# A change to a kernel

A Trainium2 kernel in raw Bass. Each change is traced through the code before it is run; then its result is given, and at the end why.

## The inputs

The reference program's inputs, by name, type and shape:

~~~text
x: float32 [16, 256, 512]
ctx_1024: float32 [16, 256, 256]
mask_BxS2_bf1: bool [16, 256]
L0_xattn_Wq: float32 [512, 2048]
L0_xattn_Wk: float32 [256, 1024]
L0_xattn_Wv: float32 [256, 1024]
L0_xattn_Wo: float32 [2048, 512]
L0_ffn_gate_w: float32 [32, 512]
L0_ffn_gate_bias: float32 [32]
L0_ffn_w1: float32 [32, 512, 256]
L0_ffn_w2: float32 [32, 256, 512]
L0_ffn_w3: float32 [32, 512, 256]
L0_ffn_shared_gate: float32 [512, 512]
L0_ffn_shared_up: float32 [512, 512]
L0_ffn_shared_down: float32 [512, 512]
~~~

## The kernel

This version passes the check below. Parts that the changes do not touch are left out, as marked.

~~~python
from contextlib import ExitStack
import numpy as np
import concourse.bass as bass
import concourse.mybir as mybir
F32, F16, U32, U8 = mybir.dt.float32, mybir.dt.float16, mybir.dt.uint32, mybir.dt.uint8
ALU = mybir.AluOpType
ACT = mybir.ActivationFunctionType
AX = mybir.AxisListType
P = 128
B, T, D = 16, 256, 512
S, DC = 256, 256
HEADS, KV, HD = 16, 8, 128
PAIR = HEADS // KV
E, TOPK, GROUPS, TOPG = 32, 4, 4, 2
F, FS = 256, 512
ROUTE_SCALE = 2.0
CAP = 2 * (2 * 256 * TOPK // E)
N = B * T
EPG = E // GROUPS
TB, SB, KD, KC, FB, FSB = T // P, S // P, D // P, DC // P, F // P, FS // P
TURNS = B * KV
assert CAP == P
W_S = 64.0
X_S = 64.0
C_S = 16.0
V_S = 16.0
P_S = 1024.0
HS_S = 64.0
HE_S = 16.0
MASKED = 1e30
LN_EPS = 1e-5
SCORE_SCALE = 1.0 / float(np.sqrt(np.float32(HD)))
# ... lines 33 to 35 left out
class Queue:
    def __init__(self):
        self.steps, self.seen = [], {}
    def wait(self, *marks):
        for mark in marks:
            if mark is None:
                continue
            signal, value = mark
            if self.seen.get(id(signal), 0) < value:
                self.seen[id(signal)] = value
                self.steps.append(lambda eng, h=signal.handle, v=value: eng.wait_ge(h, v))
    def do(self, build, signal=None, by=1):
        if signal is None:
            self.steps.append(build)
            return None
        self.steps.append(lambda eng, h=signal.handle: build(eng).then_inc(h, by))
        signal.value += by
        return (signal, signal.value)
# ... lines 54 to 61 left out
def build(nc, x, ctx_t, mask, mask_cols, wq, wk, wv, wo, gate_t, gate_bias, w1, w2, w3,
          shared_gate, shared_up, shared_down, out):
    stack = ExitStack()
    with stack:
        def sbuf(name, shape, dt=F32):
            return stack.enter_context(nc.sbuf_tensor(name, [P] + list(shape), dt))
# ... lines 68 to 72 left out
        def signal(name):
            return Signal(stack.enter_context(nc.semaphore(name)))
        xn2_rows = nc.dram_tensor("xn2_rows", (N + CAP, D), F32, kind="Internal").ap()
        slot_table = nc.dram_tensor("slot_table", (CAP * E, 2), U32, kind="Internal").ap()
# ... lines 77 to 89 left out
        CHUNK = 2048
        weight_in = [sbuf(f"weight_in{n}", [CHUNK]) for n in range(2)]
        x_in = [sbuf(f"x_in{n}", [TB, D]) for n in range(2)]
        normed = sbuf("normed", [TB, D])
        xn_t = [split(f"xn_t{n}", [KD, T]) for n in range(2)]
# ... lines 95 to 110 left out
        mean_var = sbuf("mean_var", [TB, 2])
        var_eps = sbuf("var_eps", [TB])
        rstd = sbuf("rstd", [TB])
        minus_half = sbuf("minus_half", [TB])
        x1 = sbuf("x1", [TB, D])
        xn2 = sbuf("xn2", [TB, D])
        xn2_t = split("xn2_t", [KD, T])
# ... lines 118 to 123 left out
        score = sbuf("score", [TB, E])
# ... lines 125 to 133 left out
        chosen = sbuf("chosen", [TB, TOPK])
# ... lines 135 to 137 left out
        weight = sbuf("weight", [TB, TOPK])
# ... lines 139 to 144 left out
        position = sbuf("position", [TB, E])
        my_position = sbuf("my_position", [TB, TOPK])
# ... lines 147 to 150 left out
        blank = sbuf("blank", [E, 2], U32)
        EW = KD * 2 * F + FB * D
        AHEAD = 3
# ... lines 154 to 163 left out
        def bank(name):
            return stack.enter_context(nc.psum_tensor(name, [P, 512], F32))
# ... lines 166 to 170 left out
        bank_free = {}
# ... lines 172 to 178 left out
        dve_stats, pool_rstd, dve_normed = signal("dve_stats"), signal("pool_rstd"), signal("dve_normed")
        dve_residual, act_fn, dve_glu = signal("dve_residual"), signal("act_fn"), signal("dve_glu")
# ... lines 181 to 192 left out
        mark = {}
        def load(signal_, dst, src, *after):
            sync.wait(*after)
            return sync.do(lambda e: e.dma_start(dst, src), signal_, 16)
        def product(dst, a, b, first, last):
            pe.do(lambda e: e.matmul(dst, a.hi, b.hi, start=first, stop=False))
            pe.do(lambda e: e.matmul(dst, a.hi, b.lo, start=False, stop=False))
            final = lambda e: e.matmul(dst, a.lo, b.hi, start=False, stop=last)
            return final
        def products(dst, pairs, sig=None, first=True, last=True):
            for n, (a, b) in enumerate(pairs):
                final = product(dst, a, b, first and n == 0, last and n == len(pairs) - 1)
                end = n == len(pairs) - 1
                m = pe.do(final, sig if end else None)
            return m
        def split_psum(src, dst, scale, ready, vector_scale=None):
            s = scale if vector_scale is None else vector_scale
            act.wait(ready)
            hi = act.do(lambda e: e.activation(dst.hi, src, ACT.Copy, scale=s), act_hi)
            dve.wait(hi)
            return dve.do(lambda e: e.scalar_tensor_tensor(dst.lo, src, s, dst.hi, ALU.mult, ALU.subtract), dve_lo)
        def split_sbuf(src, dst, scale, ready, free=None):
            pool.wait(ready, free)
            hi = pool.do(lambda e: e.tensor_scalar(dst.hi, src, scale, 1.0, ALU.mult, ALU.mult), pool_hi)
            dve.wait(ready, free, hi)
            return dve.do(lambda e: e.scalar_tensor_tensor(dst.lo, src, scale, dst.hi, ALU.mult, ALU.subtract), dve_lo)
        def constants():
            pool.do(lambda e: e.memset(ident[:, :], 0.0), consts)
            pool.do(lambda e: e.memset(earlier[:, :], 1.0), consts)
            pool.do(lambda e: e.memset(lower[:, :, :], 1.0), consts)
            pool.do(lambda e: e.memset(xn2[:, 0, :], 0.0), consts)
            pool.do(lambda e: e.memset(blank[:, :, 1], 0), consts)
            m = pool.do(lambda e: e.memset(minus_half[:, :], -0.5), consts)
            pool.wait(m)
# ... lines 227 to 234 left out
            pool.do(lambda e: e.iota(expert_no[:, :], pattern=[[1, E]], base=0, channel_multiplier=0,
                                     allow_small_or_imprecise_dtypes=True), consts)
            m = pool.do(lambda e: e.iota(blank[:, :, 0], pattern=[[0, E]], base=N, channel_multiplier=1), consts)
            mark["consts"] = m
            for q in (pool, dve, pe, act):
# ... lines 240 to 248 left out
        def blank_rows():
            load(out_blank, slot_table.rearrange("(p e) c -> p (e c)", e=E), blank[:, :, :].rearrange("p e c -> p (e c)"),
                 mark["consts"])
            load(out_blank, xn2_rows[N:N + CAP, :], xn2[:, 0, :])
            load(out_blank, out[N:N + CAP, :], xn2[:, 0, :])
            mark["blank"] = (out_blank, out_blank.value)
        weight_jobs = []
        def weight_job(name, dst, src, rows, cols):
            weight_jobs.append((name, dst, src, rows, cols))
        def rows_of(w):
            return w.rearrange("(k p) n -> p k n", p=P)
        def plan_weights():
            weight_job("wk", wk_s, rows_of(wk), KC, KV * HD)
            weight_job(("wq", 0), wq_s[:, :, 0:512], rows_of(wq)[:, :, 0:512], KD, 512)
            weight_job("wv", wv_s, rows_of(wv), KC, KV * HD)
            for c in range(4):
                if c:
                    weight_job(("wq", c), wq_s[:, :, c * 512:(c + 1) * 512], rows_of(wq)[:, :, c * 512:(c + 1) * 512], KD, 512)
                weight_job(("wo", c), wo_s[:, 4 * c:4 * c + 4, :], rows_of(wo)[:, 4 * c:4 * c + 4, :], 4, D)
            weight_job("gate", gate_s, rows_of(gate_t), KD, E)
            weight_job("sg", sg_s, rows_of(shared_gate), KD, FS)
            weight_job("su", su_s, rows_of(shared_up), KD, FS)
            weight_job("sd", sd_s, rows_of(shared_down), FSB, D)
        loaded, prepared = [0], [0]
        def load_weight():
            if loaded[0] == len(weight_jobs):
                return
            n = loaded[0]
            name, dst, src, rows, cols = weight_jobs[n]
            buf = weight_in[n % 2][:, 0:rows * cols].rearrange("p (k n) -> p k n", k=rows)
            mark["in", name] = load(in_weight[n % 2], buf, src, mark.get(("weight_free", n % 2)))
            loaded[0] += 1
        def prepare_weight():
            if prepared[0] == len(weight_jobs):
                return
            n = prepared[0]
            name, dst, src, rows, cols = weight_jobs[n]
            buf = weight_in[n % 2][:, 0:rows * cols].rearrange("p (k n) -> p k n", k=rows)
            mark[name] = mark["weight_free", n % 2] = split_sbuf(buf, dst, W_S, mark["in", name])
            prepared[0] += 1
            load_weight()
        def load_x(b):
            mark["x", b] = load(in_x[b % 2], x_in[b % 2][:, :, :],
                                x[b * T:(b + 1) * T, :].rearrange("(t p) d -> p t d", p=P), mark.get(("x1", b - 2)))
        def load_ctx(b):
            mark["ctx_in", b] = load(in_ctx, ctx_in[:, :, :], ctx_t[:, b * S:(b + 1) * S].rearrange("(k p) s -> p k s", p=P),
                                     mark.get(("ctx", b - 1)))
        def prepare_ctx(b):
            mark["ctx", b] = split_sbuf(ctx_in[:, :, :], ctx_s[b % 2], C_S, mark["ctx_in", b],
                                        mark.get(("key_pe", (b - 1) * KV - 1)))
        def load_mask(b):
            mark["mask_in", b] = load(in_mask, mask_in[:, :], mask[b:b + 1, :].broadcast_to([P, S]),
                                      mark.get(("mask", b - 1)))
        def prepare_mask(b):
            pool.wait(mark["mask_in", b], mark.get(("max", (b - 1) * KV - 1)))
            mark["mask", b] = pool.do(lambda e: e.tensor_scalar(mask_add[b % 2][:, :], mask_in[:, :], -1.0, MASKED,
                                                                ALU.add, ALU.mult), pool_mask)
        def layer_norm(src, dst, ready, free):
            dve.wait(ready, mark.get("rstd"))
            for t in range(TB):
                m = dve.do(lambda e, t=t: e.bn_stats(stats[:, t, :], src[:, t, :]), dve_stats)
            dve.wait(m)
            for t in range(TB):
                m = dve.do(lambda e, t=t: e.bn_aggr(mean_var[:, t, :], stats[:, t, :]), dve_stats)
            pool.wait(m, mark.get("normed_last"))
            m = pool.do(lambda e: e.tensor_scalar(var_eps[:, :], mean_var[:, :, 1], LN_EPS, 1.0, ALU.add, ALU.mult), pool_rstd)
            pool.wait(m)
            m = mark["rstd"] = pool.do(lambda e: e.tensor_tensor(rstd[:, :], var_eps[:, :], minus_half[:, :], ALU.pow), pool_rstd)
            def apply():
                dve.wait(m, *free)
                for t in range(TB):
                    r = dve.do(lambda e, t=t: e.tensor_scalar(dst[:, t, :], src[:, t, :], mean_var[:, t, 0:1], rstd[:, t:t + 1],
                                                              ALU.subtract, ALU.mult), dve_normed)
                mark["normed_last"] = r
                return r
            return apply
        def transpose_rows(src, dst, t, ready, free, scale):
            dstb = ps_fill[1]
            pe.wait(ready, bank_free.get("fill1"))
            for k in range(KD):
                m = pe.do(lambda e, k=k: e.transpose(dstb[:, k * P:(k + 1) * P], src[:, t, k * P:(k + 1) * P], ident[:, :]),
                          pe_fill if k == KD - 1 else None)
            act.wait(*free)
            r = split_psum(dstb[:, :].rearrange("p (k t) -> p k t", k=KD), dst[:, :, t * P:(t + 1) * P], scale, m)
            bank_free["fill1"] = r
            return r
        def query(i, h):
            b, g = divmod(i, KV)
            pe.wait(mark["xn_t", b], mark["wq", g // 2], bank_free.get("query"))
            n = (g * PAIR + h) * HD
            m = products(ps_query[:, h * T:(h + 1) * T],
                         [(wq_s[:, k, n:n + HD], xn_t[b % 2][:, k, :]) for k in range(KD)],
                         pe_query if h == PAIR - 1 else None)
            if h < PAIR - 1:
                return
            act.wait(mark.get(("score_pe", i - 1)))
            mark["query_pe", i] = m
            mark["query", i] = bank_free["query"] = split_psum(ps_query[:, :], q_t, 1.0 / (W_S * X_S), m)
        def key(i):
            b, g = divmod(i, KV)
            pe.wait(mark["ctx", b], mark["wk"], bank_free.get("fill0"))
            m = products(ps_fill[0][:, 0:S], [(wk_s[:, k, g * HD:(g + 1) * HD], ctx_s[b % 2][:, k, :]) for k in range(KC)], pe_key)
            mark["key_pe", i] = m
            act.wait(mark.get(("score_pe", i - 1)))
            mark["key", i] = bank_free["fill0"] = split_psum(ps_fill[0][:, 0:S], k_t, 1.0 / (W_S * C_S), m)
        def value(b, half, s):
            cols = slice(half * 512, (half + 1) * 512)
            pe.wait(mark["ctx", b], mark["wv"], bank_free.get("fill1"))
            m = products(ps_fill[1][:, :], [(ctx_s[b % 2][:, k, s * P:(s + 1) * P], wv_s[:, k, cols]) for k in range(KC)], pe_fill)
            act.wait(mark.get(("head_pe", (b - 1) * KV - 1)))
            n = b * SB + s
            mark["value", b, half, s] = bank_free["fill1"] = split_psum(
                ps_fill[1][:, :], v_s[b % 2][:, s, cols], None, m, vector_scale=value_scale[:, n:n + 1])
        def scores(i):
            pe.wait(mark["query", i], mark["key", i], bank_free.get("score"))
            for h in range(PAIR):
                for t in range(TB):
                    c = h * T + t * P
                    m = products(ps_score[h][:, t * S:(t + 1) * S], [(q_t[:, c:c + P], k_t)],
                                 pe_score if t == TB - 1 else None)
                mark["score_pe", i, h] = m
            mark["score_pe", i] = m
        def softmax_exp(i):
            b = i // KV
            dve.wait(mark["mask", b], mark.get(("trans_pe", i - 1)))
            for c in range(PAIR * TB):
                h, t = divmod(c, TB)
                dve.wait(mark["score_pe", i, h])
                m = dve.do(lambda e, c=c, h=h, t=t: e.tensor_tensor_reduce(
                    out=probs[:, c, :], in0=ps_score[h][:, t * S:(t + 1) * S], in1=mask_add[b % 2][:, :],
                    scale=-SCORE_SCALE, scalar=3e38, op0=ALU.add, op1=ALU.min, accum_out=neg_max[:, c:c + 1]), dve_max)
                act.wait(m)
                a = act.do(lambda e, c=c: e.activation(probs[:, c, :], probs[:, c, :], ACT.Exp, bias=neg_max[:, c:c + 1],
                                                       scale=-1.0, accum_out=prob_sum[:, c:c + 1]), act_exp)
            mark["max", i] = bank_free["score"] = m
            mark["exp", i] = a
        def softmax_norm(i):
            dve.wait(mark["exp", i], mark.get(("norm", i - 1)))
            r = dve.do(lambda e: e.reciprocal(prob_inv[:, :], prob_sum[:, :]), dve_inv)
            pool.wait(r)
            for c in range(PAIR * TB):
                m = pool.do(lambda e, c=c: e.tensor_scalar(probs[:, c, :], probs[:, c, :], prob_inv[:, c:c + 1], P_S,
                                                           ALU.mult, ALU.mult), pool_norm)
            mark["norm", i] = m
        def transpose_probs(i):
            pe.wait(mark["norm", i], bank_free.get("fill0"), bank_free.get("fill1"))
            ms = []
            for s in range(SB):
                for c in range(PAIR * TB):
                    m = pe.do(lambda e, s=s, c=c: e.transpose(ps_fill[s][:, c * P:(c + 1) * P], probs[:, c, s * P:(s + 1) * P],
                                                              ident[:, :]), pe_trans if c == PAIR * TB - 1 else None)
                ms.append(m)
            mark["trans_pe", i] = ms[-1]
            act.wait(mark.get(("head_pe", i - 1)))
            for s in range(SB):
                mark["probs", i] = bank_free[f"fill{s}"] = split_psum(ps_fill[s][:, :], p_t[:, s, :], 1.0, ms[s])
        def attend(i):
            b, g = divmod(i, KV)
            pe.wait(mark["probs", i], mark["value", b, g // 4, 0], mark["value", b, g // 4, 1], bank_free.get("head"))
            m = products(ps_head[:, :], [(v_s[b % 2][:, s, g * HD:(g + 1) * HD], p_t[:, s, :]) for s in range(SB)], pe_head)
            mark["head_pe", i] = m
            act.wait(mark.get(("out_pe", i - 1)))
            mark["head", i] = bank_free["head"] = split_psum(ps_head[:, :], o_t, 1.0 / P_S, m)
        def project(i):
            b, g = divmod(i, KV)
            pe.wait(mark["head", i], mark["wo", g // 2], bank_free.get("out") if g == 0 else None)
            for t in range(TB):
                m = products(ps_out[t][:, :], [(o_t[:, h * T + t * P:h * T + (t + 1) * P], wo_s[:, g * PAIR + h, :])
                                               for h in range(PAIR)],
                             pe_out if t == TB - 1 else None, first=g == 0, last=g == KV - 1)
            mark["out_pe", i] = m
        def residual(b):
            dve.wait(mark["out_pe", b * KV + KV - 1], mark["x", b], mark.get(("rows_out", b - 1)))
            for t in range(TB):
                m = dve.do(lambda e, t=t: e.scalar_tensor_tensor(x1[:, t, :], ps_out[t][:, :], 1.0 / (V_S * W_S),
                                                                 x_in[b % 2][:, t, :], ALU.mult, ALU.add), dve_residual)
            mark["x1", b] = bank_free["out"] = m
        def gate(b):
            pe.wait(mark["xn2_t", b], mark["gate"], bank_free.get("fill1"))
            for t in range(TB):
                m = products(ps_fill[1][:, t * E:(t + 1) * E],
                             [(xn2_t[:, k, t * P:(t + 1) * P], gate_s[:, k, :]) for k in range(KD)],
                             pe_fill if t == TB - 1 else None)
            act.wait(m)
            m = act.do(lambda e: e.activation(exp_neg[:, :, :], ps_fill[1][:, 0:TB * E].rearrange("p (t e) -> p t e", e=E),
                                              ACT.Exp, scale=-1.0 / (W_S * X_S)), act_fn)
            bank_free["fill1"] = mark["exp_neg", b] = m
        def chain(build_):
            m = dve.do(build_, dve_route)
            dve.wait(m)
            return m
        def choose(b):
            dve.wait(mark["exp_neg", b])
            chain(lambda e: e.tensor_scalar(exp_neg[:, :, :], exp_neg[:, :, :], 1.0, None, ALU.add))
            chain(lambda e: e.reciprocal(score[:, :, :], exp_neg[:, :, :]))
            mark["score_read", b] = chain(lambda e: e.tensor_tensor(
                biased[:, :, :], score[:, :, :], bias_row[:, :].unsqueeze(1).broadcast_to([P, TB, E]), ALU.add))
            flat = biased[:, :, :].rearrange("p t e -> p (t e)")
            for g in range(TB * GROUPS):
                m = dve.do(lambda e, g=g: e.max(group_top[:, g, :], flat[:, g * EPG:(g + 1) * EPG]), dve_route)
            dve.wait(m)
            top = group_top[:, :, :].rearrange("p (t g) k -> p t g k", t=TB)
            chain(lambda e: e.tensor_tensor(group_score[:, :, :], top[:, :, :, 0], top[:, :, :, 1], ALU.add))
            full = [P, TB, GROUPS, GROUPS]
            mine = group_score[:, :, :].unsqueeze(3).broadcast_to(full)
            other = group_score[:, :, :].unsqueeze(2).broadcast_to(full)
            dve.do(lambda e: e.tensor_tensor(beats[:, :, :, :], other, mine, ALU.is_gt))
            chain(lambda e: e.tensor_tensor(ties[:, :, :, :], other, mine, ALU.is_equal))
            chain(lambda e: e.tensor_tensor(ties[:, :, :, :], ties[:, :, :, :],
                                            lower[:, :, :].unsqueeze(1).broadcast_to(full), ALU.mult))
            chain(lambda e: e.tensor_tensor(beats[:, :, :, :], beats[:, :, :, :], ties[:, :, :, :], ALU.add))
            chain(lambda e: e.reduce_sum(group_rank[:, :, :], beats[:, :, :, :], AX.X))
            chain(lambda e: e.tensor_scalar(group_rank[:, :, :], group_rank[:, :, :], float(TOPG), None, ALU.is_lt))
            by_group = biased[:, :, :].rearrange("p t (g e) -> p (t g) e", g=GROUPS)
            chain(lambda e: e.tensor_tensor(by_group, by_group, group_rank[:, :, :].rearrange("p t g -> p (t g)")
                                            .unsqueeze(2).broadcast_to([P, TB * GROUPS, EPG]), ALU.mult))
            for t in range(TB):
                m = dve.do(lambda e, t=t: e.max(top8[:, t, :], biased[:, t, :]), dve_route)
            dve.wait(m)
            for t in range(TB):
                m = dve.do(lambda e, t=t: e.max_index(top8_at[:, t, :], top8[:, t, :], biased[:, t, :]), dve_route)
            dve.wait(m)
            chain(lambda e: e.tensor_copy(chosen[:, :, :], top8_at[:, :, 0:TOPK]))
            for t in range(TB):
                m = dve.do(lambda e, t=t: e.tensor_tensor(
                    one_hot[:, t, :, :], expert_no[:, :].unsqueeze(1).broadcast_to([P, TOPK, E]),
                    chosen[:, t, :].unsqueeze(2).broadcast_to([P, TOPK, E]), ALU.is_equal), dve_route)
            dve.wait(m, mark.get(("rank_pe", b - 1)))
            def count_uses(e):
                with nc.allow_low_precision(reason="0 and 1 are exact in float16"):
                    return e.reduce_sum(uses[:, :, :], one_hot[:, :, :, :].rearrange("p t k e -> p t e k"), AX.X)
            mark["uses", b] = dve.do(count_uses, dve_route)
            pick(score, weight)
            chain(lambda e: e.reduce_sum(weight_sum[:, :], weight[:, :, :], AX.X))
            chain(lambda e: e.tensor_scalar(weight_sum[:, :], weight_sum[:, :], 1e-20, None, ALU.add))
            chain(lambda e: e.reciprocal(weight_inv[:, :], weight_sum[:, :]))
            chain(lambda e: e.tensor_scalar(weight_inv[:, :], weight_inv[:, :], ROUTE_SCALE, None, ALU.mult))
            dve.wait(mark.get(("scattered", b - 2)))
            mark["weight", b] = dve.do(lambda e: e.tensor_tensor(
                entry[b % 2][:, :, :, 1].bitcast(F32), weight[:, :, :], weight_inv[:, :].unsqueeze(2).broadcast_to([P, TB, TOPK]),
                ALU.mult), dve_route)
        def pick(table_, dst):
            for t in range(TB):
                m = dve.do(lambda e, t=t: e.tensor_tensor(
                    picked[:, t, :, :], one_hot[:, t, :, :], table_[:, t, :].unsqueeze(1).broadcast_to([P, TOPK, E]), ALU.mult),
                    dve_route)
            dve.wait(m)
            chain(lambda e: e.reduce_sum(dst[:, :, :], picked[:, :, :, :], AX.X))
        def rank(b):
            ps = ps_fill[1]
            pe.wait(mark["uses", b], bank_free.get("fill1"))
            for t in range(TB):
                for u in range(t + 1):
                    pe.do(lambda e, t=t, u=u: e.matmul(ps[:, t * E:(t + 1) * E], (earlier if u == t else ones)[:, :],
                                                       uses[:, u, :], start=u == 0, stop=u == t))
            for u in range(TB):
                m = pe.do(lambda e, u=u: e.matmul(ps[:, TB * E:(TB + 1) * E], ones[:, :], uses[:, u, :], start=u == 0,
                                                  stop=u == TB - 1), pe_fill if u == TB - 1 else None)
            mark["rank_pe", b] = m
        def place(b):
            ps = ps_fill[1]
            dve.wait(mark["rank_pe", b])
            chain(lambda e: e.tensor_tensor(position[:, :, :], ps[:, 0:TB * E].rearrange("p (t e) -> p t e", e=E),
                                            taken[:, :].unsqueeze(1).broadcast_to([P, TB, E]), ALU.add))
            bank_free["fill1"] = chain(lambda e: e.tensor_tensor(taken[:, :], ps[:, TB * E:(TB + 1) * E], taken[:, :], ALU.add))
            pick(position, my_position)
            chain(lambda e: e.scalar_tensor_tensor(slot_f[:, :, :], my_position[:, :, :], float(E), chosen[:, :, :],
                                                   ALU.mult, ALU.add))
            mark["slot", b] = dve.do(lambda e: e.tensor_copy(slot_at[b % 2][:, :, :], slot_f[:, :, :]), dve_route)
        def record(b):
            pool.wait(mark.get(("scattered", b - 2)))
            pool.do(lambda e: e.iota(entry[b % 2][:, :, :, 0], pattern=[[P, TB], [0, TOPK]], base=b * T, channel_multiplier=1),
                    pool_entry)
            pool.wait((pool_entry, pool_entry.value), mark["weight", b], mark["slot", b], mark["blank"])
            for t in range(TB):
                for k in range(TOPK):
                    m = pool.do(lambda e, t=t, k=k: e.indirect_dma_start(
                        slot_table, bass.IndirectOffsetOnAxis(ap=slot_at[b % 2][:, t, k:k + 1], axis=0),
                        entry[b % 2][:, t, k, :], None, bounds_check=CAP * E - 1, oob_is_err=False), scattered[b % 2], 16)
            mark["scattered", b] = m
        def swiglu(g_psum, u_psum, dst, scale, ready, free):
            k = 1.0 / (W_S * X_S)
            act.wait(ready, mark.get("glu_last"))
            m = act.do(lambda e: e.activation(tanh_g[:, :], g_psum, ACT.Tanh, scale=0.5 * k), act_fn)
            dve.wait(m)
            m = dve.do(lambda e: e.scalar_tensor_tensor(gated[:, :], tanh_g[:, :], 1.0, g_psum, ALU.add, ALU.mult), dve_glu)
            dve.wait(m, *free)
            m = dve.do(lambda e: e.scalar_tensor_tensor(dst, gated[:, :], 0.5 * k * k * scale, u_psum, ALU.mult, ALU.mult), dve_glu)
            mark["glu_last"] = m
            return m
        def shared_up_part(b, f):
            pe.wait(mark["xn2_t", b], mark["sg"], mark["su"], bank_free.get("fill1"))
            for n, w in enumerate((sg_s, su_s)):
                m = products(ps_fill[1][:, n * T:(n + 1) * T], [(w[:, k, f * P:(f + 1) * P], xn2_t[:, k, :]) for k in range(KD)],
                             pe_fill if n else None)
            mark["xn2_t_read", b] = m
            m = swiglu(ps_fill[1][:, 0:T], ps_fill[1][:, T:2 * T], hidden[:, :], HS_S, m, [mark.get("hidden_read")])
            bank_free["fill1"] = m
            pool.wait(m, mark.get(("shared_pe", b - 1)))
            m = pool.do(lambda e: e.tensor_scalar(h_t.hi[:, f, :], hidden[:, :], 1.0, 1.0, ALU.mult, ALU.mult), pool_hi)
            pool.wait(m)
            mark["hidden", b] = mark["hidden_read"] = pool.do(
                lambda e: e.tensor_tensor(h_t.lo[:, f, :], hidden[:, :], h_t.hi[:, f, :], ALU.subtract), pool_hi)
        def shared_down_part(b, t):
            pe.wait(mark["hidden", b], mark["sd"], bank_free.get("fill1"))
            m = products(ps_fill[1][:, :], [(h_t[:, f, t * P:(t + 1) * P], sd_s[:, f, :]) for f in range(FSB)], pe_fill)
            mark["shared_pe", b] = m
            dve.wait(m, mark["x1", b])
            m = bank_free["fill1"] = dve.do(lambda e: e.scalar_tensor_tensor(
                x1[:, t, :], ps_fill[1][:, :], 1.0 / (HS_S * W_S), x1[:, t, :], ALU.mult, ALU.add), dve_residual)
            r = b * T + t * P
            mark["rows_out", b] = load(out_rows, out[r:r + P, :], x1[:, t, :], m)
        norms = {}
        def before_x(b):
            norms["x"] = layer_norm(x_in[b % 2], normed, mark["x", b], [mark.get(("xn_t", b - 1))])
        def apply_x(b):
            mark["normed", b] = norms["x"]()
        def x_t(b, t):
            mark["xn_t", b] = transpose_rows(normed, xn_t[b % 2], t, mark["normed", b],
                                             [mark.get(("query_pe", (b - 1) * KV - 1))], X_S)
        def before_xn2(b):
            norms["x1"] = layer_norm(x1, xn2, mark["x1", b],
                                     [mark.get(("xn2_out", b - 1)), mark.get(("xn2_t", b - 1)), mark["blank"]])
        def apply_xn2(b):
            m = mark["xn2", b] = norms["x1"]()
            mark["xn2_out", b] = load(out_xn2, xn2_rows[b * T:(b + 1) * T, :].rearrange("(t p) d -> p t d", p=P),
                                      xn2[:, :, :], m)
        def xn2_transposed(b, t):
            mark["xn2_t", b] = transpose_rows(xn2, xn2_t, t, mark["xn2", b], [mark.get(("xn2_t_read", b - 1))], X_S)
        def fillers(b, j):
            ahead, behind = b + 1 < B, 0 <= b - 1
            a, z = b + 1, b - 1
            none = lambda: None
            table_ = {
                0: [ahead and (lambda: value(a, 0, 0)), ahead and (lambda: value(a, 0, 1))],
                1: [ahead and (lambda: value(a, 1, 0)), ahead and (lambda: value(a, 1, 1))],
                2: [behind and (lambda: xn2_transposed(z, 0)), behind and (lambda: xn2_transposed(z, 1))],
                3: [behind and (lambda: gate(z)), behind and (lambda: shared_up_part(z, 0))],
                4: [ahead and (lambda: x_t(a, 0)), behind and (lambda: shared_up_part(z, 1))],
                5: [ahead and (lambda: x_t(a, 1)), behind and (lambda: shared_up_part(z, 2))],
                6: [behind and (lambda: (rank(z), place(z))), behind and (lambda: shared_up_part(z, 3))],
                7: [behind and (lambda: shared_down_part(z, 0)), behind and (lambda: shared_down_part(z, 1))],
            }
            return [f or none for f in table_[j]]
        def side_work(b, j):
            ahead, behind = b + 1 < B, 0 <= b - 1
            if j == 1:
                if behind:
                    before_xn2(b - 1)
                    apply_xn2(b - 1)
                if ahead:
                    load_x(b + 1)
                    load_mask(b + 1)
            if j == 2 and ahead:
                prepare_mask(b + 1)
                before_x(b + 1)
            if j == 3:
                if ahead:
                    apply_x(b + 1)
                if behind:
                    choose(b - 1)
            if j == 4 and b + 2 < B:
                load_ctx(b + 2)
            if j == 7:
                if behind:
                    record(b - 1)
                if b + 2 < B:
                    prepare_ctx(b + 2)
        def prologue():
            plan_weights()
            load_ctx(0)
# ... lines 620 to 624 left out
            blank_rows()
            prepare_ctx(0)
            load_ctx(1)
            prepare_weight()
            before_x(0)
            apply_x(0)
            for t in range(TB):
                x_t(0, t)
            key(0)
            prepare_weight()
            for h in range(PAIR):
                query(0, h)
            prepare_mask(0)
            prepare_ctx(1)
        prepare_at = {0: 2, 2: 2, 4: 2, 6: 2, 7: 1, 8: 1, 9: 1}
        def attention():
            for i in range(TURNS + 1):
                b, j = divmod(i, KV)
                if i < TURNS:
                    scores(i)
                    softmax_exp(i)
                if i == 0:
                    prepare_weight()
                if i == 0:
                    for half in range(2):
                        for s in range(SB):
                            value(0, half, s)
                if i + 1 < TURNS:
                    query(i + 1, 0)
                if i:
                    attend(i - 1)
                if i < TURNS:
                    softmax_norm(i)
                first, second = fillers(b, j) if i < TURNS else (lambda: None,) * 2
                first()
                if i + 1 < TURNS:
                    query(i + 1, 1)
                    key(i + 1)
                second()
                if i:
                    project(i - 1)
                for _ in range(prepare_at.get(i, 0)):
                    prepare_weight()
                if i < TURNS:
                    side_work(b, j)
                    transpose_probs(i)
                if i and j == 0:
                    residual(b - 1)
        def expert_views(n):
            w = expert_in[n % AHEAD]
            up = w[:, 0:KD * 2 * F].rearrange("p (k n) -> p k n", k=KD)
            down = w[:, KD * 2 * F:].rearrange("p (k n) -> p k n", k=FB)
            return up, down
        def load_expert(e_):
            up, down = expert_views(e_)
            after = [mark.get(("expert_split", e_ - AHEAD)), mark["query_pe", TURNS - 1], mark["key_pe", TURNS - 1]]
            sig = in_expert[e_ % AHEAD]
            load(sig, up[:, :, 0:F], w1[e_].rearrange("(p k) n -> p k n", p=P), *after)
            load(sig, up[:, :, F:2 * F], w3[e_].rearrange("(p k) n -> p k n", p=P))
            mark["expert_in", e_] = load(sig, down, w2[e_].rearrange("(p k) n -> p k n", p=P))
        def prepare_expert(e_, part):
            src, dst = expert_in[e_ % AHEAD], expert_w[e_ % AHEAD]
            third = EW // 3
            at = slice(part * third, (part + 1) * third)
            free = [mark.get(("expert_y_pe", e_ - AHEAD)), mark["out_pe", TURNS - 1]]
            if part < 2:
                act.wait(mark["expert_in", e_], *free)
                m = act.do(lambda e: e.activation(dst.hi[:, at], src[:, at], ACT.Copy, scale=W_S), act_hi)
            else:
                pool.wait(mark["expert_in", e_], *free)
                m = pool.do(lambda e: e.tensor_scalar(dst.hi[:, at], src[:, at], W_S, 1.0, ALU.mult, ALU.mult), pool_hi)
            dve.wait(mark["expert_in", e_], m, *free)
            mark["expert_split", e_] = dve.do(lambda e: e.scalar_tensor_tensor(
                dst.lo[:, at], src[:, at], W_S, dst.hi[:, at], ALU.mult, ALU.subtract), dve_lo)
        def load_table():
            m = load(in_table, table[:, :, :].rearrange("p e c -> p (e c)"), slot_table.rearrange("(p e) c -> p (e c)", e=E),
                     mark["scattered", B - 1], mark["scattered", B - 2])
            dve.wait(m)
            pool.wait(m)
            mark["slot_weight"] = dve.do(lambda e: e.tensor_scalar(slot_weight[:, :], table[:, :, 1].bitcast(F32),
                                                                   1.0 / (HE_S * W_S), None, ALU.mult), dve_route)
            act.wait(mark["slot_weight"])
        def gather(e_):
            pool.wait(mark.get(("rows_pe", e_ - 3)), mark["xn2_out", B - 1], mark["x1", B - 1], mark["x1", B - 2])
            mark["gathered", e_] = pool.do(lambda e: e.indirect_dma_start(
                rows_in[e_ % 3], None, xn2_rows, bass.IndirectOffsetOnAxis(ap=table[:, e_, 0:1], axis=0),
                bounds_check=N + CAP - 1, oob_is_err=True), gathered[e_ % 3], 16)
        def expert_rows(e_):
# ... lines 713 to 718 left out
            mark["rows_pe", e_] = m
            act.wait(mark.get(("expert_up_pe", e_ - 2)), mark["query_pe", TURNS - 1])
            mark["rows_t", e_] = bank_free[f"fill{e_ % 2}"] = split_psum(
                ps[:, :].rearrange("p (k c) -> p k c", k=KD), rows_t[e_ % 2][:, :, 0:P], X_S, m)
        def expert_up(e_):
            ps = ps_score[e_ % 2]
            w = expert_w[e_ % AHEAD][:, 0:KD * 2 * F]
            pe.wait(mark["rows_t", e_], mark["expert_split", e_], bank_free.get(f"up{e_ % 2}"), bank_free.get("score"))
            m = products(ps[:, :], [(rows_t[e_ % 2][:, k, 0:P], w[:, k * 2 * F:(k + 1) * 2 * F]) for k in range(KD)], pe_score)
            mark["expert_up_pe", e_] = m
# ... lines 729 to 754 left out
        def tail():
            z = B - 1
            for e_ in range(AHEAD):
                load_expert(e_)
            before_xn2(z)
            apply_xn2(z)
            for t in range(TB):
                xn2_transposed(z, t)
            gate(z)
            choose(z)
            shared_up_part(z, 0)
            rank(z)
            place(z)
            record(z)
            load_table()
            for e_ in range(3):
                gather(e_)
# ... lines 772 to 779 left out
        def experts():
# ... lines 781 to 800 left out
            pool.wait(mark["added", E - 1])
            sync.wait(mark["rows_out", B - 1], mark["xn2_out", B - 1], mark["blank"])
        prologue()
        attention()
# ... lines 805 to 812 left out
def kernel(x, ctx_1024, mask_BxS2_bf1, L0_xattn_Wq, L0_xattn_Wk, L0_xattn_Wv, L0_xattn_Wo, L0_ffn_gate_w, L0_ffn_gate_bias,
# ... lines 814 to 830 left out
    args = [nc.dram_tensor(k, a.shape, mybir.dt.from_np(a.dtype), kind="ExternalInput").ap() for k, a in arrays.items()]
    out = nc.dram_tensor("out_rows_dram", (N + CAP, D), F32, kind="ExternalOutput").ap()
# ... lines 833 to 836 left out
~~~

## The check

Each version is built for the chip and then run in the instruction-level simulator with its race detector on. The run must end, and the outputs must be finite and agree with the reference within bounds. A version can fail by a data race, a semaphore race, a deadlock, NaN or inf, wrong values, a read of memory that it has not written, or a refusal by the build. The simulator fills memory that was never written with NaN and refuses most reads of bytes that still belong to an earlier tile.

## Change 1, to the kernel above

~~~diff
--- before.py
+++ after.py
@@ -1,3 +1,4 @@
+from collections import deque
 from contextlib import ExitStack
 import numpy as np
 import concourse.bass as bass
@@ -216,6 +217,18 @@
             hi = pool.do(lambda e: e.tensor_scalar(dst.hi, src, scale, 1.0, ALU.mult, ALU.mult), pool_hi)
             dve.wait(ready, free, hi)
             return dve.do(lambda e: e.scalar_tensor_tensor(dst.lo, src, scale, dst.hi, ALU.mult, ALU.subtract), dve_lo)
+        side = deque()
+        def begin(name, pieces):
+            side.append((name, pieces))
+        def piece():
+            if side and next(side[0][1], "end") == "end":
+                side.popleft()
+                piece()
+        def finish(name):
+            while any(n == name for n, _ in side):
+                _, pieces = side.popleft()
+                for _ in pieces:
+                    pass
         def constants():
             pool.do(lambda e: e.memset(ident[:, :], 0.0), consts)
             pool.do(lambda e: e.memset(earlier[:, :], 1.0), consts)
@@ -279,14 +292,16 @@
             mark["in", name] = load(in_weight[n % 2], buf, src, mark.get(("weight_free", n % 2)))
             loaded[0] += 1
         def prepare_weight():
-            if prepared[0] == len(weight_jobs):
-                return
             n = prepared[0]
             name, dst, src, rows, cols = weight_jobs[n]
             buf = weight_in[n % 2][:, 0:rows * cols].rearrange("p (k n) -> p k n", k=rows)
-            mark[name] = mark["weight_free", n % 2] = split_sbuf(buf, dst, W_S, mark["in", name])
             prepared[0] += 1
+            for k in range(rows):
+                mark[name] = mark["weight_free", n % 2] = split_sbuf(buf[:, k], dst[:, k], W_S, mark["in", name])
+                if k < rows - 1:
+                    yield
             load_weight()
+            yield
         def load_x(b):
             mark["x", b] = load(in_x[b % 2], x_in[b % 2][:, :, :],
                                 x[b * T:(b + 1) * T, :].rearrange("(t p) d -> p t d", p=P), mark.get(("x1", b - 2)))
@@ -307,6 +322,8 @@
             dve.wait(ready, mark.get("rstd"))
             for t in range(TB):
                 m = dve.do(lambda e, t=t: e.bn_stats(stats[:, t, :], src[:, t, :]), dve_stats)
+                if t < TB - 1:
+                    yield
             dve.wait(m)
             for t in range(TB):
                 m = dve.do(lambda e, t=t: e.bn_aggr(mean_var[:, t, :], stats[:, t, :]), dve_stats)
@@ -314,14 +331,12 @@
             m = pool.do(lambda e: e.tensor_scalar(var_eps[:, :], mean_var[:, :, 1], LN_EPS, 1.0, ALU.add, ALU.mult), pool_rstd)
             pool.wait(m)
             m = mark["rstd"] = pool.do(lambda e: e.tensor_tensor(rstd[:, :], var_eps[:, :], minus_half[:, :], ALU.pow), pool_rstd)
-            def apply():
-                dve.wait(m, *free)
-                for t in range(TB):
-                    r = dve.do(lambda e, t=t: e.tensor_scalar(dst[:, t, :], src[:, t, :], mean_var[:, t, 0:1], rstd[:, t:t + 1],
-                                                              ALU.subtract, ALU.mult), dve_normed)
-                mark["normed_last"] = r
-                return r
-            return apply
+            yield
+            yield
+            dve.wait(m, *free)
+            for t in range(TB):
+                mark["normed_last"] = dve.do(lambda e, t=t: e.tensor_scalar(
+                    dst[:, t, :], src[:, t, :], mean_var[:, t, 0:1], rstd[:, t:t + 1], ALU.subtract, ALU.mult), dve_normed)
         def transpose_rows(src, dst, t, ready, free, scale):
             dstb = ps_fill[1]
             pe.wait(ready, bank_free.get("fill1"))
@@ -422,7 +437,8 @@
             for t in range(TB):
                 m = dve.do(lambda e, t=t: e.scalar_tensor_tensor(x1[:, t, :], ps_out[t][:, :], 1.0 / (V_S * W_S),
                                                                  x_in[b % 2][:, t, :], ALU.mult, ALU.add), dve_residual)
-            mark["x1", b] = bank_free["out"] = m
+                mark["x1", b] = bank_free["out"] = m
+                yield
         def gate(b):
             pe.wait(mark["xn2_t", b], mark["gate"], bank_free.get("fill1"))
             for t in range(TB):
@@ -443,12 +459,15 @@
             chain(lambda e: e.reciprocal(score[:, :, :], exp_neg[:, :, :]))
             mark["score_read", b] = chain(lambda e: e.tensor_tensor(
                 biased[:, :, :], score[:, :, :], bias_row[:, :].unsqueeze(1).broadcast_to([P, TB, E]), ALU.add))
+            yield
             flat = biased[:, :, :].rearrange("p t e -> p (t e)")
             for g in range(TB * GROUPS):
                 m = dve.do(lambda e, g=g: e.max(group_top[:, g, :], flat[:, g * EPG:(g + 1) * EPG]), dve_route)
             dve.wait(m)
+            yield
             top = group_top[:, :, :].rearrange("p (t g) k -> p t g k", t=TB)
             chain(lambda e: e.tensor_tensor(group_score[:, :, :], top[:, :, :, 0], top[:, :, :, 1], ALU.add))
+            yield
             full = [P, TB, GROUPS, GROUPS]
             mine = group_score[:, :, :].unsqueeze(3).broadcast_to(full)
             other = group_score[:, :, :].unsqueeze(2).broadcast_to(full)
@@ -457,42 +476,52 @@
             chain(lambda e: e.tensor_tensor(ties[:, :, :, :], ties[:, :, :, :],
                                             lower[:, :, :].unsqueeze(1).broadcast_to(full), ALU.mult))
             chain(lambda e: e.tensor_tensor(beats[:, :, :, :], beats[:, :, :, :], ties[:, :, :, :], ALU.add))
+            yield
             chain(lambda e: e.reduce_sum(group_rank[:, :, :], beats[:, :, :, :], AX.X))
             chain(lambda e: e.tensor_scalar(group_rank[:, :, :], group_rank[:, :, :], float(TOPG), None, ALU.is_lt))
+            yield
             by_group = biased[:, :, :].rearrange("p t (g e) -> p (t g) e", g=GROUPS)
             chain(lambda e: e.tensor_tensor(by_group, by_group, group_rank[:, :, :].rearrange("p t g -> p (t g)")
                                             .unsqueeze(2).broadcast_to([P, TB * GROUPS, EPG]), ALU.mult))
             for t in range(TB):
                 m = dve.do(lambda e, t=t: e.max(top8[:, t, :], biased[:, t, :]), dve_route)
             dve.wait(m)
+            yield
             for t in range(TB):
                 m = dve.do(lambda e, t=t: e.max_index(top8_at[:, t, :], top8[:, t, :], biased[:, t, :]), dve_route)
             dve.wait(m)
+            yield
             chain(lambda e: e.tensor_copy(chosen[:, :, :], top8_at[:, :, 0:TOPK]))
             for t in range(TB):
                 m = dve.do(lambda e, t=t: e.tensor_tensor(
                     one_hot[:, t, :, :], expert_no[:, :].unsqueeze(1).broadcast_to([P, TOPK, E]),
                     chosen[:, t, :].unsqueeze(2).broadcast_to([P, TOPK, E]), ALU.is_equal), dve_route)
+            yield
             dve.wait(m, mark.get(("rank_pe", b - 1)))
             def count_uses(e):
                 with nc.allow_low_precision(reason="0 and 1 are exact in float16"):
                     return e.reduce_sum(uses[:, :, :], one_hot[:, :, :, :].rearrange("p t k e -> p t e k"), AX.X)
             mark["uses", b] = dve.do(count_uses, dve_route)
-            pick(score, weight)
+            yield
+            yield from pick(score, weight)
+            yield
             chain(lambda e: e.reduce_sum(weight_sum[:, :], weight[:, :, :], AX.X))
             chain(lambda e: e.tensor_scalar(weight_sum[:, :], weight_sum[:, :], 1e-20, None, ALU.add))
             chain(lambda e: e.reciprocal(weight_inv[:, :], weight_sum[:, :]))
             chain(lambda e: e.tensor_scalar(weight_inv[:, :], weight_inv[:, :], ROUTE_SCALE, None, ALU.mult))
+            yield
             dve.wait(mark.get(("scattered", b - 2)))
             mark["weight", b] = dve.do(lambda e: e.tensor_tensor(
                 entry[b % 2][:, :, :, 1].bitcast(F32), weight[:, :, :], weight_inv[:, :].unsqueeze(2).broadcast_to([P, TB, TOPK]),
                 ALU.mult), dve_route)
+            yield
         def pick(table_, dst):
             for t in range(TB):
                 m = dve.do(lambda e, t=t: e.tensor_tensor(
                     picked[:, t, :, :], one_hot[:, t, :, :], table_[:, t, :].unsqueeze(1).broadcast_to([P, TOPK, E]), ALU.mult),
                     dve_route)
             dve.wait(m)
+            yield
             chain(lambda e: e.reduce_sum(dst[:, :, :], picked[:, :, :, :], AX.X))
         def rank(b):
             ps = ps_fill[1]
@@ -511,10 +540,12 @@
             chain(lambda e: e.tensor_tensor(position[:, :, :], ps[:, 0:TB * E].rearrange("p (t e) -> p t e", e=E),
                                             taken[:, :].unsqueeze(1).broadcast_to([P, TB, E]), ALU.add))
             bank_free["fill1"] = chain(lambda e: e.tensor_tensor(taken[:, :], ps[:, TB * E:(TB + 1) * E], taken[:, :], ALU.add))
-            pick(position, my_position)
+        def find_slots(b):
+            yield from pick(position, my_position)
             chain(lambda e: e.scalar_tensor_tensor(slot_f[:, :, :], my_position[:, :, :], float(E), chosen[:, :, :],
                                                    ALU.mult, ALU.add))
             mark["slot", b] = dve.do(lambda e: e.tensor_copy(slot_at[b % 2][:, :, :], slot_f[:, :, :]), dve_route)
+            yield
         def record(b):
             pool.wait(mark.get(("scattered", b - 2)))
             pool.do(lambda e: e.iota(entry[b % 2][:, :, :, 0], pattern=[[P, TB], [0, TOPK]], base=b * T, channel_multiplier=1),
@@ -558,21 +589,20 @@
                 x1[:, t, :], ps_fill[1][:, :], 1.0 / (HS_S * W_S), x1[:, t, :], ALU.mult, ALU.add), dve_residual)
             r = b * T + t * P
             mark["rows_out", b] = load(out_rows, out[r:r + P, :], x1[:, t, :], m)
-        norms = {}
-        def before_x(b):
-            norms["x"] = layer_norm(x_in[b % 2], normed, mark["x", b], [mark.get(("xn_t", b - 1))])
-        def apply_x(b):
-            mark["normed", b] = norms["x"]()
+        def normalise_x(b):
+            yield from layer_norm(x_in[b % 2], normed, mark["x", b], [mark.get(("xn_t", b - 1))])
+            mark["normed", b] = mark["normed_last"]
+            yield
         def x_t(b, t):
             mark["xn_t", b] = transpose_rows(normed, xn_t[b % 2], t, mark["normed", b],
                                              [mark.get(("query_pe", (b - 1) * KV - 1))], X_S)
-        def before_xn2(b):
-            norms["x1"] = layer_norm(x1, xn2, mark["x1", b],
-                                     [mark.get(("xn2_out", b - 1)), mark.get(("xn2_t", b - 1)), mark["blank"]])
-        def apply_xn2(b):
-            m = mark["xn2", b] = norms["x1"]()
+        def normalise_x1(b):
+            yield from layer_norm(x1, xn2, mark["x1", b],
+                                  [mark.get(("xn2_out", b - 1)), mark.get(("xn2_t", b - 1)), mark["blank"]])
+            m = mark["xn2", b] = mark["normed_last"]
             mark["xn2_out", b] = load(out_xn2, xn2_rows[b * T:(b + 1) * T, :].rearrange("(t p) d -> p t d", p=P),
                                       xn2[:, :, :], m)
+            yield
         def xn2_transposed(b, t):
             mark["xn2_t", b] = transpose_rows(xn2, xn2_t, t, mark["xn2", b], [mark.get(("xn2_t_read", b - 1))], X_S)
         def fillers(b, j):
@@ -590,30 +620,21 @@
                 7: [behind and (lambda: shared_down_part(z, 0)), behind and (lambda: shared_down_part(z, 1))],
             }
             return [f or none for f in table_[j]]
-        def side_work(b, j):
+        def begin_side_work(b, j):
             ahead, behind = b + 1 < B, 0 <= b - 1
             if j == 1:
+                finish("residual")
                 if behind:
-                    before_xn2(b - 1)
-                    apply_xn2(b - 1)
+                    begin("x1 normed", normalise_x1(b - 1))
                 if ahead:
                     load_x(b + 1)
                     load_mask(b + 1)
             if j == 2 and ahead:
                 prepare_mask(b + 1)
-                before_x(b + 1)
-            if j == 3:
-                if ahead:
-                    apply_x(b + 1)
-                if behind:
-                    choose(b - 1)
+                begin("x normed", normalise_x(b + 1))
             if j == 4 and b + 2 < B:
                 load_ctx(b + 2)
-            if j == 7:
-                if behind:
-                    record(b - 1)
-                if b + 2 < B:
-                    prepare_ctx(b + 2)
+        before_fillers = {2: "x1 normed", 4: "x normed", 6: "chosen"}
         def prologue():
             plan_weights()
             load_ctx(0)
@@ -625,13 +646,14 @@
             blank_rows()
             prepare_ctx(0)
             load_ctx(1)
-            prepare_weight()
-            before_x(0)
-            apply_x(0)
+            begin("wk", prepare_weight())
+            begin("x", normalise_x(0))
+            finish("x")
             for t in range(TB):
                 x_t(0, t)
             key(0)
-            prepare_weight()
+            begin("wq", prepare_weight())
+            finish("wq")
             for h in range(PAIR):
                 query(0, h)
             prepare_mask(0)
@@ -640,36 +662,57 @@
         def attention():
             for i in range(TURNS + 1):
                 b, j = divmod(i, KV)
+                for _ in range(prepare_at.get(i, 0) + (i == 0)):
+                    begin("weight", prepare_weight())
+                    if i == 0 and "wv" not in mark:
+                        finish("weight")
                 if i < TURNS:
+                    begin_side_work(b, j)
                     scores(i)
                     softmax_exp(i)
-                if i == 0:
-                    prepare_weight()
                 if i == 0:
                     for half in range(2):
                         for s in range(SB):
                             value(0, half, s)
                 if i + 1 < TURNS:
                     query(i + 1, 0)
+                piece()
                 if i:
                     attend(i - 1)
                 if i < TURNS:
                     softmax_norm(i)
+                if j in before_fillers:
+                    finish(before_fillers[j])
                 first, second = fillers(b, j) if i < TURNS else (lambda: None,) * 2
                 first()
+                if i < TURNS and b and j == 3:
+                    begin("chosen", choose(b - 1))
+                if i < TURNS and b and j == 6:
+                    begin("slots", find_slots(b - 1))
+                piece()
                 if i + 1 < TURNS:
                     query(i + 1, 1)
+                    piece()
                     key(i + 1)
+                piece()
                 second()
+                piece()
                 if i:
                     project(i - 1)
-                for _ in range(prepare_at.get(i, 0)):
-                    prepare_weight()
+                piece()
+                if i < TURNS and j == 7:
+                    if b:
+                        finish("slots")
+                        record(b - 1)
+                    if b + 2 < B:
+                        prepare_ctx(b + 2)
+                if prepare_at.get(i, 0):
+                    finish("weight")
                 if i < TURNS:
-                    side_work(b, j)
                     transpose_probs(i)
                 if i and j == 0:
-                    residual(b - 1)
+                    begin("residual", residual(b - 1))
+                piece()
         def expert_views(n):
             w = expert_in[n % AHEAD]
             up = w[:, 0:KD * 2 * F].rearrange("p (k n) -> p k n", k=KD)
@@ -756,15 +799,19 @@
             z = B - 1
             for e_ in range(AHEAD):
                 load_expert(e_)
-            before_xn2(z)
-            apply_xn2(z)
+            finish("residual")
+            begin("x1 normed", normalise_x1(z))
+            finish("x1 normed")
             for t in range(TB):
                 xn2_transposed(z, t)
             gate(z)
-            choose(z)
+            begin("chosen", choose(z))
+            finish("chosen")
             shared_up_part(z, 0)
             rank(z)
             place(z)
+            begin("slots", find_slots(z))
+            finish("slots")
             record(z)
             load_table()
             for e_ in range(3):
~~~

### Trace

1. Hunks in diff order.
- Import `deque`; add `side`, `begin`, `piece`, `finish`: host-side FIFO of generators.
- `prepare_weight`: a generator, one `split_sbuf` per row block k (`pool_hi`, `dve_lo`), bounds test gone.
- `layer_norm`: yields after the first `bn_stats` and twice before the apply (`stats`, `mean_var`, `rstd`).
- `residual`: one tile per piece; marks `x1` and `bank_free["out"]` set each tile.
- `choose`, `pick`: yields. `place` loses its last part to `find_slots`.
- `normalise_x`, `normalise_x1` replace before/apply pairs.
- `begin_side_work` moves to the start of a turn; `record` and `prepare_ctx` move into `attention`.
- `prologue`, `attention`, `tail` issue through the FIFO.

2. FIFO mechanics. A bare `yield` returns None, which is not `"end"`, so `piece()` advances the head once; an exhausted head is popped and the next is tried. `finish(name)` pops from the left until no entry has that name, so earlier entries also run whole. Only the head is ever advanced, so two generators never interleave with each other, only with the main stream.

3. Could queues deadlock? Every wait takes a mark that is already in `mark` when emitted, hence an instruction emitted earlier. Every queue keeps emission order. Waits always point backwards in one total order, so no cycle exists. What remains is a mark that is missing, partial or stale.

4. Weight count. Jobs: wk, wq0, wv, wo0, wq1, wo1, wq2, wo2, wq3, wo3, gate, sg, su, sd = 14. Generators: 2 in the prologue, 2+1 at i=0, 2 each at i=2, 4, 6, and 1 each at 7, 8, 9: 2+3+6+3 = 14. The removed `len(weight_jobs)` test is never needed.

5. Prologue. Is `wk` ever finished? `finish("x")` pops `wk` first, runs it, then x. `key(0)` follows. `finish("wq")` precedes `query(0, h)`. Same order as before.

6. Partial weight marks: `mark[name]` now exists after k=0. At i=0 the first generator is wv and `"wv" not in mark` forces `finish("weight")`; the later two (wo0, wq1) wait in the FIFO. `value(0, ...)` sees the full wv. `finish("weight")` at the end of i=0 completes wo0 and wq1; `project(0)` is at i=1 and `query(2)` at i=1. wo1, wq2 end at i=2; used by `project(2)` at i=3 and `query(4)` at i=3. wo2, wq3 end at i=4; used at i=5. wo3 ends at i=6; `project(6)` is at i=7. gate, sg, su, sd end by i=9; first use is i=11. No reader meets a partial mark.

7. Reuse of `weight_in`. `load_weight()` runs after the last k, so `weight_free` holds the last `dve_lo` count of that job, and that DVE step waited on its last Pool `hi`. Pool and Vector queues are FIFO, so both readers of all rows are covered. Operands `buf[:, k]` and `dst[:, k]` are [128, cols] SBUF on Pool and DVE, legal; row order and bytes unchanged. The indexing body of `split` is partly left out; sliced splits such as `wq_s[:, :, 0:512]` are already indexed views.

8. Residual, the sharpest place. At i=8b the end of the turn does `begin("residual", residual(b-1))` and `piece()`: tile 0 is emitted, `bank_free["out"]` covers only tile 0. Does a project with g=0 read it then? `project(8b)` is in turn 8b+1, whose `begin_side_work` runs first with j=1 and calls `finish("residual")`. Tile 1 is emitted and the mark covers both before PE writes `ps_out[0]` and `ps_out[1]` again. `load_x(b+1)` comes after that finish too, so `mark.get(("x1", b - 1))` is whole and protects the same `x_in` slot. At i=9 the FIFO is [residual, weight]; only residual is popped. At i=128 tile 0 is emitted, and `tail` finishes the rest before `normalise_x1(15)`.

9. Residual's own waits are taken at its first `next`: `out_pe` of the last turn (set by `project(i-1)` just before), `x`, and `rows_out` of the block before, set at j=7 of the preceding block. All present.

10. Norms. Could x and x1 share `stats`, `mean_var`, `rstd` at once? x1 normed begins at j=1 and is finished at j=2 before `xn2_transposed`; x normed begins at j=2 behind it and is finished at j=4 before `x_t`. FIFO order makes `mark.get("rstd")` and `mark.get("normed_last")` name the previous norm. The apply still carries `dve.wait(m, *free)`, with m local. The free marks, `xn_t` of block b and `xn2_t` of the block before, were finalised many turns earlier, so early evaluation is not stale. `normed_last` is copied immediately after the `yield from`.

11. i=9: the FIFO is [weight, x1 normed] after residual leaves, and `finish("weight")` leaves x1 normed. Nothing is skipped.

12. `choose(b-1)` is begun after `first()`, which is `gate(z)` at j=3, so `exp_neg` has a mark. Do yields part a write from its fence? After `one_hot` a yield comes before `dve.wait(m, ...)`, but the wait still precedes `count_uses`, and no foreign piece reads `one_hot`. The same-engine read-after-write rule (the Trainium skill, the VectorE page) is therefore still met. In `pick` the wait precedes the yield. `finish("chosen")` at j=6 precedes `rank(z)`, so `uses` and `weight` are marked.

13. `find_slots` begins after `place` wrote `position`. It reuses `picked`, and choose is done. It is finished at j=7 before `record`, which waits on `mark["slot", b]` and `mark["weight", b]`. `slot_at[b % 2]` reuse remains behind `scattered` b-2, waited on DVE in `choose`. The next `choose` starts at j=3 of the next block. The tail finishes each in the same order.

14. Moved loads. `prepare_mask(b+1)` at the start of j=2 waits `max` of turn 8b-1, already set; `load_mask` was at j=1. `load_ctx(b+2)` at j=4 waits `ctx` b+1, set at the previous j=7 or in the prologue. `prepare_ctx(b+2)` at j=7 waits `key_pe` 8b+7, emitted in turn 8b+6.

15. Late binding: lambdas in generators bind `t=t` or `g=g`, and other names belong to one generator instance. No pieces touch `ps_fill` banks; residual reads only `ps_out`. No memory is added. `carve` and the hidden prologue lines are left out and not judged.

16. Weighing: no fault found. The riskiest access is the deferred read of `ps_out[1]`, closed by `finish("residual")` at j=1 ahead of `project`. Next is the partial weight mark, closed by `finish("weight")` each turn. The forecast is a pass.

Verdict before the run: it passes the check (chance of passing: 90 in 100).

### Result

The version passed the check.

## Why change 1 passed

A near version failed with a data race:

~~~text
RaceCondition: Single-core race (core 0)
WRITE(x_in0) without proper synchronization with prior op READ(x_in0) which is DVE instruction #215, but this WRITE is only synchronized with DVE instructions through #206. The current op is SDMA packets on HWDGE queue of SP (qSPDynamicHW) engines 0,1,2,3,4,5,6,7,8,9,10,11,12,13,14,15 (#26 on engine 0).
[cut]
~~~

From that version to this one:

~~~diff
--- before.py
+++ after.py
@@ -624,4 +624,5 @@
             ahead, behind = b + 1 < B, 0 <= b - 1
             if j == 1:
+                finish("residual")
                 if behind:
                     begin("x1 normed", normalise_x1(b - 1))
@@ -634,5 +635,5 @@
             if j == 4 and b + 2 < B:
                 load_ctx(b + 2)
-        before_fillers = {2: "x1 normed", 4: "x normed", 6: "chosen", 1: "residual"}
+        before_fillers = {2: "x1 normed", 4: "x normed", 6: "chosen"}
         def prologue():
             plan_weights()
~~~

`residual(b - 1)` is now emitted in two pieces. The `piece()` ending turn 8b emits tile 0 only and already sets `mark["x1", b]`. In turn 8b+1, `load_x(b + 1)` waits on `mark.get(("x1", b - 2))`, which resolves to the mark of block b-1, and overwrites the same `x_in` slot. Tile 1 still has to read that slot. `finish("residual")`, first under `if j == 1:`, emits tile 1 and moves the mark to its count before `load_x` takes it. It also precedes `project`, which rewrites both `ps_out` banks.

The near version emitted tile 1 only at the first `piece()` of turn 8b+1, with the `finish` through `before_fillers[1]` behind it, after `begin_side_work` had emitted the load. The load therefore carried tile 0's count. The message fits: a write of `x_in0` on the SP queue is synchronized with DVE only through #206, while DVE #215 reads it. It gives no tile; tile 0 as #206 and tile 1 as #215 is likely, with b = 1 and `load_x(2)`. A later `finish` cannot strengthen a wait already queued.

The deciding rule comes from the code: a wait holds the count its mark had when emitted. The message confirms the missing order. The earlier kernel emitted both tiles before setting the mark.

On a chip. No chip run of this version is shown, and a pass in the simulator leaves that open.

The trace in hindsight. The forecast was right. Step 8 decided it: tile 0 alone is marked at the end of turn 8b, and `load_x(b+1)` "comes after that finish too", so the x1 mark is whole. That is exactly the order the near version lacked. Step 16 named the read of `ps_out[1]` as riskiest; the near run broke on `x_in0`, which step 8 had also closed. The counts hold: 2+3+6+3 = 14 weight jobs, and the turns given for weights, `key_pe` and `rows_out` agree with the code. Step 7 touches the left-out body of `split`, and step 15 leaves `carve` and hidden prologue lines unjudged; the pass settles those for the simulator only.

To carry over. When a block that sets a completion mark is cut into deferred pieces, check each consumer that takes the mark, loads into reused input buffers included, and confirm the last piece is emitted before the consumer's wait is.
